# A change to a kernel

A Trainium2 kernel in raw Bass. Each change is traced through the code before it is run; then its result is given, and at the end why.

## The inputs

From the reference program:

~~~python
kernel_name = 'mk_xattn_ffn_d4_seqx_r4_756ab0'
~~~

The reference program's inputs, by name, type and shape:

~~~text
x: float32 [16, 256, 256]
ctx_2048: float32 [16, 256, 512]
itok_Bx1_68_817: int32 [16, 1]
mask_BxS2_if0: int32 [16, 256]
mask_BxS2_ik0: int32 [16, 256]
mask_BxS2_fk1: float32 [16, 256]
L0_xattn_b: float32 [256]
L0_ffn_router_w: float32 [256, 8]
L0_ffn_w1: float32 [8, 256, 1024]
L0_ffn_w2: float32 [8, 1024, 256]
L0_ffn_bias: float32 [1, 1, 256]
L1_xattn_W_in: float32 [256, 256]
L1_xattn_b_in: float32 [256]
L1_xattn_g_res: float32 [256]
L1_xattn_g_init: float32 [512]
L1_ffn_gate_w: float32 [8, 256]
L1_ffn_w_gate: float32 [8, 256, 352]
L1_ffn_w_up: float32 [8, 256, 352]
L1_ffn_w_down: float32 [8, 352, 256]
L1_ffn_sw_gate: float32 [256, 352]
L1_ffn_sw_up: float32 [256, 352]
L1_ffn_sw_down: float32 [352, 256]
L1_ffn_shared_gate_w: float32 [1, 256]
L2_xattn_b: float32 [1]
L2_ffn_n1_w: float32 [256]
L2_ffn_n2_w: float32 [256]
L2_ffn_wq: float32 [256, 256]
L2_ffn_wk: float32 [256, 256]
L2_ffn_wv: float32 [256, 256]
L2_ffn_wo: float32 [256, 256]
L2_ffn_qn_w: float32 [16]
L2_ffn_kn_w: float32 [16]
L2_ffn_gate_w: float32 [4, 256]
L2_ffn_e0_up: float32 [512, 256]
L2_ffn_e0_down: float32 [256, 512]
L2_ffn_e1_w1: float32 [512, 256]
L2_ffn_e1_w2: float32 [512, 256]
L2_ffn_e1_down: float32 [256, 512]
L2_ffn_e2_l1: float32 [512, 256]
L2_ffn_e2_l2: float32 [512, 512]
L2_ffn_e2_l3: float32 [512, 512]
L2_ffn_e2_l4: float32 [256, 512]
L2_ffn_e3_down: float32 [256, 256]
L2_ffn_e3_up: float32 [512, 256]
L2_ffn_e3_out: float32 [256, 512]
L3_xattn_W_src: float32 [512, 512]
L3_xattn_b_src: float32 [512]
L3_xattn_W_tgt: float32 [256, 256]
L3_xattn_b_tgt: float32 [256]
L3_xattn_W_out: float32 [256, 512]
L3_xattn_b_out: float32 [256]
L3_ffn_weight: float32 [256, 256]
L3_ffn_bias: float32 [256]
~~~

## The kernel

This version passes the check below. Parts that the changes do not touch are left out, as marked.

~~~python
from contextlib import ExitStack
import numpy as np
import concourse.bass as bass
from concourse import mybir
P = 128
F32 = mybir.dt.float32
BF16 = mybir.dt.bfloat16
I32 = mybir.dt.int32
U32 = mybir.dt.uint32
ALU = mybir.AluOpType
ACT = mybir.ActivationFunctionType
AX = mybir.AxisListType
F16 = mybir.dt.float16
B, S, D = 16, 256, 256
DC = 512
NT = B * S // P
TB = S // P
KD = D // P
# ... lines 19 to 35 left out
def renew_semaphores(nc):
    nc.clear_and_free_semaphores(SPENT)
    SPENT.clear()
    nc.all_engine_barrier()
class Stage:
    def __init__(self, nc, name):
        self.nc, self.name, self.stack, self.sems = nc, name, ExitStack(), []
    def __enter__(self):
        self.stack.__enter__()
        return self
    def __exit__(self, *a):
        SPENT.extend(self.sems)
        return self.stack.__exit__(*a)
    def sb(self, name, shape, dt=F32):
        return self.stack.enter_context(self.nc.sbuf_tensor(f"{self.name}_{name}", shape, dt))
    def ps(self, name, shape=(P, 512), dt=F32):
        return self.stack.enter_context(self.nc.psum_tensor(f"{self.name}_{name}", list(shape), dt))
    def sem(self, name):
        s = self.nc.alloc_semaphore(name=f"{self.name}_{name}")
        self.sems.append(s)
        return s
# ... lines 57 to 59 left out
    NQ = 4
    GQ = NT // NQ
    def __init__(self, nc, g, src, out, kind="ln", scale=1.0, gain=None, turned=None,
                 live=None, fetch=(), halved=True, given=None, by_act=False, finish=None):
        self.by_act, self.finish = by_act, finish
        self.given = given
        self.live, self.fetch = live, fetch
        self.halved = halved and gain is None
        self.nc, self.g, self.src, self.out, self.kind, self.scale = nc, g, src, out, kind, scale
        self.gain, self.turned = gain, turned
        self.double = kind in ("ln_rms", "ln_rms2")
# ... lines 71 to 77 left out
        self.stats_done, self.mv_done, self.step = st.sem("n_stats_done"), st.sem("n_mv_done"), st.sem("n_step")
        self.root_in = [st.sem(f"n_root_in{i}") for i in range(2)]
        self.roots = [st.sem(f"n_roots{i}") for i in range(2)]
# ... lines 81 to 95 left out
    def then(self, dve, m):
        m.then_inc(self.step, 1)
        self.n += 1
        dve.wait_ge(self.step, self.n)
    def rooted(self, eng, q, which=0):
# ... lines 101 to 188 left out
    def on_vector(self, dve, before=lambda dve, q: None, after=lambda dve: None):
# ... lines 190 to 239 left out
    def on_pool(self, pool, before=lambda pool, q: None):
# ... lines 241 to 263 left out
        for dst, src in self.fetch:
# ... lines 265 to 315 left out
def norm_stage(nc, name, norm):
    with Stage(nc, name) as st:
        norm.place(st)
        with nc.Block() as block:
            @block.sync
            def _(sp):
                norm.on_sync(sp)
            @block.vector
            def _(dve):
                norm.on_vector(dve)
            @block.gpsimd
            def _(pool):
                norm.on_pool(pool)
            @block.tensor
            def _(pe):
                norm.on_tensor(pe)
            @block.scalar
            def _(act):
                norm.on_scalar(act)
def attention_stage(nc, g, name, heads, kv, q_res, out_res, keys=None, causal=False, clears=(), moments=None):
    dh = D // heads
    rows = 1024 // heads
# ... lines 338 to 341 left out
    HALF = heads // 2
# ... lines 343 to 345 left out
    RING, VR, NPF = 6, 5, 3 * G
# ... lines 347 to 354 left out
    bias = None if keys is None else g.bias[keys]
    with Stage(nc, name) as st:
        kvb = st.sb("kv", [P, 2, TB, 2 * D])
# ... lines 358 to 362 left out
        mx = [st.sb(f"mx{i}", [P, TB, HALF], F16) for i in range(2)]
# ... lines 364 to 367 left out
        on = [st.sb(f"on{i}", [P, 2, TB, P // 2]) for i in range(2)]
# ... lines 369 to 383 left out
        scored, maxed = st.sem("scored"), st.sem("maxed")
# ... lines 385 to 493 left out
                def add(h):
                    b = h // 2
                    x = g.x[:, b * TB:(b + 1) * TB, h % 2 * P:h % 2 * P + P].rearrange("p u (s c) -> p s u c", s=2)
                    pool.wait_ge(o_mul, h + 1)
                    nc.gpsimd.tensor_tensor(out=x, in0=x, in1=on[h % 2][:, :, :, :], op=ALU.add).then_inc(o_done, 1)
# ... lines 499 to 736 left out
        loaded, iota_done, step = st.sem("loaded"), st.sem("iota_done"), st.sem("step")
        x_in, zeroed = [st.sem(f"x_in{q}") for q in range(4)], st.sem("zeroed")
        most_done, all_most = st.sem("most_done"), st.sem("all_most")
        moments = Moments(nc, g, g.x)
# ... lines 741 to 776 left out
                def then(m):
                    m.then_inc(step, 1)
                    n[0] += 1
                    dve.wait_ge(step, n[0])
# ... lines 781 to 810 left out
def turn_stage(nc, g, name, src, hi, lo, fetch=()):
    with Stage(nc, name) as st:
        ps = [st.ps(f"ps{i}", [P, KD, TB, P]) for i in range(4)]
        turned, hi_done, lo_done = st.sem("turned"), st.sem("hi_done"), st.sem("lo_done")
# ... lines 815 to 845 left out
def route_stage(nc, g, name, hi, lo, w, experts, c, kind, shared=False, to=None):
    E = experts
# ... lines 848 to 861 left out
        total, held, base = st.sb("total", [P, E]), st.sb("held", [P, E]), st.sb("base", [P, E])
# ... lines 863 to 868 left out
        consts, step = st.sem("consts"), st.sem("step")
# ... lines 870 to 913 left out
                def then(m):
                    m.then_inc(step, 1)
                    n[0] += 1
                    dve.wait_ge(step, n[0])
# ... lines 918 to 1023 left out
    def __init__(self, fin, fout, func, gated=False):
        self.kt = [(k, min(P, fin - k)) for k in range(0, fin, P)]
        self.chunks = [(f, min(P, fout - f)) for f in range(0, fout, P)]
        self.fin, self.fout, self.func, self.gated = fin, fout, func, gated
class Expert:
    def __init__(self, hidden, fout_from, loads):
        self.hidden, self.loads = hidden, loads
        self.down = Layer(hidden[-1].fout, D - fout_from, None)
        self.skip = fout_from
        self.mats = []
        for l in hidden:
            self.mats += [(l.fin, l.fout)] * (2 if l.gated else 1)
        self.mats.append((self.down.fin, self.down.fout))
        self.cols = sum(-(-a // P) * b for a, b in self.mats)
        self.n_chunks = 2 * sum(len(l.chunks) for l in hidden)
        self.n_units = 2 * (len(hidden) + 1)
class Unit:
    def __init__(self, n, i, l, a, at, ready, free):
        self.n, self.i, self.l, self.a = n, i, l, a
        self.at, self.ready, self.free = at, ready, free
class Piece:
    def __init__(self, mat, slot, n, src, dst, cols, rows):
        self.mat, self.slot, self.n = mat, slot, n
        self.src, self.dst, self.cols, self.rows = src, dst, cols, rows
def experts_stage(nc, g, name, hi, lo, c, experts, rows_out=None, packed=None, send=None, bias=None, moments=None, pack=None, pour=None, raw=None):
    NSTG, CUT = 3, 512
# ... lines 1050 to 1056 left out
    STG = max(-(-a // P) * b for e in experts for a, b in e.mats)
    HALVES, BLKS = gt // 2, NE * tiles // gt
    RING = 4 if packed is None else 6
    DEPTH = gt if raw is None else 2
    NW = min(2 if packed is None else 4, NE)
    cols = [max(e.cols for e in experts[i::NW]) for i in range(NW)]
# ... lines 1063 to 1066 left out
        ex = experts[first]
# ... lines 1068 to 1099 left out
    for n, ex in enumerate(experts):
        at = 0
# ... lines 1102 to 1116 left out
    with Stage(nc, name) as st:
# ... lines 1118 to 1138 left out
            ident_set, turned, copied = st.sem("ident_set"), st.sem("turned"), st.sem("copied")
# ... lines 1140 to 1143 left out
        downed, added = st.sem("downed"), st.sem("added")
# ... lines 1145 to 1153 left out
            poured = st.sem("poured")
        if bias is not None:
            bias_sb, bias_in, biased = st.sb("bias", [P, D]), st.sem("bias_in"), st.sem("biased")
# ... lines 1157 to 1166 left out
        def place(ex, m):
            return sum(-(-a // P) * b for a, b in ex.mats[0:m])
# ... lines 1169 to 1177 left out
        with nc.Block() as block:
# ... lines 1179 to 1385 left out
            def _(dve):
# ... lines 1387 to 1397 left out
                for un in plan:
                    ex, a = experts[un.n], un.a
# ... lines 1400 to 1437 left out
                if moments is not None:
                    dve.wait_ge(added, NE * tiles)
                    moments.tile(dve, NT - 1)
                    moments.gather(dve, NT - 1)
class Moments:
    def __init__(self, nc, g, src, kind="ln", double=False):
        self.nc, self.g, self.src, self.kind, self.double = nc, g, src, kind, double
        self.stats, self.mv, self.sq, self.sq2, self.rstd, self.rstd2 = g.moments
        self.GQ = Norm.GQ
    def place(self, st):
        self.stats_done, self.mv_done, self.step = st.sem("m_stats_done"), st.sem("m_mv_done"), st.sem("m_step")
        self.root_in = [st.sem(f"m_root_in{i}") for i in range(2)]
        self.roots = [st.sem(f"m_roots{i}") for i in range(2)]
        self.n = 0
    def then(self, dve, m):
        m.then_inc(self.step, 1)
        self.n += 1
        dve.wait_ge(self.step, self.n)
# ... lines 1456 to 1477 left out
    def second(self, dve, q):
        nc, g = self.nc, self.quarter(q)
        dve.wait_ge(self.roots[0], q + 1)
# ... lines 1481 to 1484 left out
    def root(self, pool, q, which=0):
        g = self.quarter(q)
# ... lines 1487 to 1493 stand in the diff
        wh, wl = st.sb("wh", [P, KT, cols], F16), st.sb("wl", [P, KT, cols], F16)
        ps = [st.ps(f"ps{i}") for i in range(4)]
        w_scaled, w_hi, w_lo, multiplied, posted, prepared = (st.sem(n) for n in (
# ... lines 1497 to 1502 stand in the diff
                if gained:
                    act.wait_ge(w_scaled, KT)
                nc.scalar.activation(wh[:, :, :], wf[:, :, :], ACT.Copy, scale=WS).then_inc(w_hi, 1)
# ... lines 1506 to 1511 stand in the diff
                    prepare(pool, t).then_inc(prepared, 1)
                    if moments is not None and t % Norm.GQ == 7 and t // Norm.GQ:
                        moments.root(pool, t // Norm.GQ - 1)
                for q in range(Norm.NQ - 1 if moments is not None and prepare is None else 0):
                    moments.root(pool, q)
            @block.tensor
            def _(pe):
                pe.wait_ge(w_lo, 1)
                for t in range(NT):
                    if t >= 4:
                        pe.wait_ge(posted, t - 3)
                    q, total, at = 0, 3 * KT, 0
# ... lines 1524 to 1530 left out
                    m.then_inc(multiplied, 1)
            @block.vector
            def _(dve):
# ... lines 1534 to 1537 left out
                    dve.wait_ge(w_scaled, KT)
                if begin is not None:
                    begin(dve)
# ... lines 1541 to 1546 stand in the diff
                        dve.wait_ge(prepared, t + 1)
                    post(dve, t, ps[t % 4][:, 0:cols]).then_inc(posted, 1)
# ... lines 1549 to 1554 stand in the diff
                    moments.gather(dve, NT - 1)
def ready(st, mats, gain=None, vector=None, cols=None):
    rows = sum(m.shape[0] for m in mats)
    a, b = cols or (0, mats[0].shape[1])
    wf = st.sb("ready_w", [P, rows // P, b - a])
    fetch, at = [], 0
# ... lines 1561 to 1572 left out
def add_to(nc, x, a=0):
    def post(dve, t, ps):
        return nc.vector.scalar_tensor_tensor(x[:, t, a:D], ps, 1.0 / WS, x[:, t, a:D], ALU.mult, ALU.add)
    return post
class Depool:
    RING, GROUP = 8, 2
    def __init__(self, g, ctx, lens, gain, bias, out):
        self.g, self.ctx, self.lens_in, self.gain_src, self.bias_src, self.out = g, ctx, lens, gain, bias, out
    def place(self, st):
# ... lines 1582 to 1589 left out
        self.gain, self.bias = st.sb("p_gain", [P, D]), st.sb("p_bias", [P, D])
        self.cx = [st.sb(f"p_cx{i}", [P, TB, DC]) for i in range(self.RING)]
        self.squared = st.sb("p_squared", [P, DC], BF16)
        self.ss, self.rstd = st.sb("p_ss", [P, NT]), st.sb("p_rstd", [P, NT])
# ... lines 1594 to 1605 left out
        self.loaded, self.consts, self.step0 = st.sem("p_loaded"), st.sem("p_consts"), st.sem("p_step0")
        self.turned, self.power_set = st.sem("p_turned"), st.sem("p_power_set")
        self.cx_in = [st.sem(f"p_cx_in{i}") for i in range(self.RING)]
        self.hits, self.counted, self.taken = st.sem("p_hits"), st.sem("p_counted"), st.sem("p_taken")
        self.squares, self.means, self.roots = st.sem("p_squares"), st.sem("p_means"), st.sem("p_roots")
        self.u_done, self.stepped, self.copied = st.sem("p_u_done"), st.sem("p_stepped"), st.sem("p_copied")
# ... lines 1612 to 1713 left out
        def then(m):
            m.then_inc(self.step0, 1)
            n[0] += 1
            dve.wait_ge(self.step0, n[0])
# ... lines 1718 to 1781 left out
def qkv_stage(nc, g, name, hi, lo, wf, q_gain, k_gain, q, k_rows, kv, xin):
    HEADS, dh, QT, QN, AHEAD = 16, D // 16, 4, NT // 4, 3
    scale = dh ** -0.5
    with Stage(nc, name) as st:
# ... lines 1786 to 1788 left out
        sq = [st.sb(f"sq{i}", [P, 2 * D]) for i in range(2)]
# ... lines 1790 to 1794 left out
        row_set, a_done, v_done = st.sem("row_set"), st.sem("a_done"), st.sem("v_done")
        q_left, k_left, v_left = st.sem("q_left"), st.sem("k_left"), st.sem("v_left")
        squared, reduced, mean_set, rooted = st.sem("squared"), st.sem("reduced"), st.sem("mean_set"), st.sem("rooted")
        step, rt_set, k_done, q_done = st.sem("step"), st.sem("rt_set"), st.sem("k_done"), st.sem("q_done")
        k_kept = st.sem("k_kept")
        v_kept = [st.sem(f"v_kept{i}") for i in range(4)]
        with nc.Block() as block:
# ... lines 1802 to 1864 left out
            def _(pool):
                _, mean, _, _, rstd, _ = g.moments
# ... lines 1867 to 1877 left out
            def _(dve):
# ... lines 1879 to 1882 left out
                nc.vector.scalar_tensor_tensor(head_gain[0][:, :], head_gain[0][:, :], scale, head_gain[1][:, :],
                                               ALU.mult, ALU.mult).then_inc(row_set, 1)
                dve.wait_ge(row_set, 1)
                nc.vector.tensor_copy(q_row[:, :, :], head_gain[0][:, :].unsqueeze(1).to_broadcast([P, HEADS, dh])
                                      ).then_inc(row_set, 1)
                dve.wait_ge(row_set, 2)
                steps = [0]
                def then(m):
                    m.then_inc(step, 1)
                    steps[0] += 1
                    dve.wait_ge(step, steps[0])
                def mean(n):
# ... lines 1895 to 1898 left out
                def norm(n):
                    dve.wait_ge(rooted, n + 1)
# ... lines 1901 to 1912 left out
                for t in range(NT):
# ... lines 1914 to 1918 left out
                    nc.vector.tensor_reduce(ms[:, t, :], sq[t % 2][:, :].rearrange("p (h d) -> p h d", d=dh),
                                            AX.X, ALU.add).then_inc(reduced, 1)
                    if t % QT == QT - 1:
                        mean(t // QT)
# ... lines 1923 to 1966 stand in the diff
                pool.wait_ge(row_set, 2)
# ... lines 1968 to 1976 stand in the diff
                def then(m):
# ... lines 1978 to 1988 stand in the diff
                then(nc.vector.tensor_scalar(scl[:, :], inv[:, :], FP8_MAX, None, ALU.mult))
                for v, v_hi, v_lo in ((am, am_hi, am_lo), (scl, s_hi, s_lo)):
                    then(nc.vector.tensor_scalar(v_hi[:, :].bitcast(U32), v[:, :].bitcast(U32), 0xFFFFF000, None,
                                                 ALU.bitwise_and))
                    then(nc.vector.tensor_tensor(v_lo[:, :], v[:, :], v_hi[:, :], ALU.subtract))
                then(nc.vector.memset(left[:, :], FP8_MAX))
                for a, b in ((am_hi, s_hi), (am_hi, s_lo), (am_lo, s_hi), (am_lo, s_lo)):
# ... lines 1996 to 2036 stand in the diff
                pe.wait_ge(w_rounded, 1)
                for t in range(NT + 1):
                    if t < NT:
                        pe.wait_ge(rounded, t // GQ + 1)
                        if t >= 2:
                            pe.wait_ge(copied, t - 1)
                        for k in range(KD):
                            m = pe.transpose(T[t % 2][:, k, :], xq[t // GQ % 2][:, t % GQ, k * P:k * P + P],
                                             ident_b[:, :])
                        m.then_inc(turned, 1)
# ... lines 2047 to 2071 stand in the diff
                    act.wait_ge(turned, t + 1)
# ... lines 2073 to 2078 stand in the diff
        self.read_row = [own.sb(f"{name}_read{i}", [P, NT], I32) for i in range(2)]
        self.weight = [own.sb(f"{name}_weight{i}", [P, NT]) for i in range(2)]
        if blocks:
            self.weight_row = own.sb(f"{name}_weight_row", [P, BLOCKS], I32)
class Send:
    GQ = 4
    def __init__(self, xn, to, rows):
        self.xn, self.to, self.rows = xn, to, rows
    def place(self, st):
        self.parts = st.sb("parts", [P, NT, 2 * D], F16)
        self.s_hi, self.s_lo, self.sent = st.sem("s_hi"), st.sem("s_lo"), st.sem("sent")
# ... lines 2090 to 2093 left out
    def lo_parts(self, nc, dve):
        for t in range(0, NT, self.GQ):
            dve.wait_ge(self.s_hi, t // self.GQ + 1)
            nc.vector.tensor_tensor(self.parts[:, t:t + self.GQ, D:2 * D], self.xn[:, t:t + self.GQ, :],
                                    self.parts[:, t:t + self.GQ, 0:D], ALU.subtract).then_inc(self.s_lo, 1)
# ... lines 2099 to 2184 left out
    RING = 4
    def __init__(self, ctx, w, bias, out, mask):
        self.ctx, self.w, self.bias, self.out, self.mask = ctx, w, bias, out, mask
    def place(self, st, g):
        KC, N = DC // P, 2 * D
        self.g = g
        self.wf = st.sb("c_wf", [P, KC, N])
        self.wh, self.wl = st.sb("c_wh", [P, KC, N], F16), st.sb("c_wl", [P, KC, N], F16)
        self.bf, self.bh = st.sb("c_bf", [P, N]), st.sb("c_bh", [P, N], F16)
        self.brow, self.ones = st.sb("c_brow", [P, N], F16), st.sb("c_ones", [P, P], F16)
        self.scale = st.sb("c_scale", [P, NT])
        self.cb = [st.sb(f"c_cb{i}", [P, TB, DC]) for i in range(3)]
        self.hi = [st.sb(f"c_hi{i}", [P, KC, P], F16) for i in range(self.RING)]
        self.lo = [st.sb(f"c_lo{i}", [P, KC, P], F16) for i in range(self.RING)]
        self.kv = [st.sb(f"c_kv{i}", [P, N]) for i in range(4)]
        self.T = [st.ps(f"c_T{i}", [P, KC, P]) for i in range(2)]
        self.Q = [st.ps(f"c_Q{i}", [P, N]) for i in range(2)]
        self.b_zero, self.b_in, self.w_in = st.sem("c_b_zero"), st.sem("c_b_in"), st.sem("c_w_in")
        self.w_hi, self.ready = st.sem("c_w_hi"), st.sem("c_ready")
        self.ctx_in = [st.sem(f"c_ctx_in{i}") for i in range(3)]
        self.turned, self.hi_done, self.lo_done = st.sem("c_turned"), st.sem("c_hi_done"), st.sem("c_lo_done")
        self.multiplied, self.left = st.sem("c_multiplied"), st.sem("c_left")
        self.stored = [st.sem(f"c_stored{i}") for i in range(4)]
# ... lines 2208 to 2213 left out
        dst = self.out.rearrange("b (u p) n -> (b u) p n", p=P)
# ... lines 2215 to 2282 left out
    def weights(self, dve):
        nc = self.g.nc
        dve.wait_ge(self.w_hi, 1)
        nc.vector.scalar_tensor_tensor(self.wl[:, :, :], self.wf[:, :, :], WS, self.wh[:, :, :],
                                       ALU.mult, ALU.subtract).then_inc(self.ready, 1)
        dve.wait_ge(self.w_hi, 2)
        nc.vector.tensor_copy(self.brow[:, :], self.bh[:, :]).then_inc(self.b_zero, 1)
        dve.wait_ge(self.b_zero, 2)
        nc.vector.scalar_tensor_tensor(self.brow[32:64, :], self.bf[32:64, :], WS, self.bh[32:64, :],
                                       ALU.mult, ALU.subtract).then_inc(self.ready, 1)
# ... lines 2293 to 2296 left out
def combine_stage(nc, g, name, to, rows, norm, project=None, fetch=()):
# ... lines 2298 to 2301 left out
        added, fetched = st.sem("added"), st.sem("fetched")
# ... lines 2303 to 2378 left out
    def __init__(self, nc, packed, mats, loads, first, experts):
        self.nc, self.first = nc, first
        self.packed, self.mats, self.loads, self.experts = packed, mats, loads, experts
        self.places, self.cols = [], 0
        for a, b in mats:
            self.places.append(self.cols)
            self.cols += -(-a // P) * b
        self.n_dma = sum((a // P > 0) + (a % P > 0) for a, _ in mats)
    def place(self, st):
        self.wf = [st.sb(f"pk_wf{i}", [P, self.cols]) for i in range(2)]
        self.wp = [st.sb(f"pk_wp{i}", [P, 2 * self.cols], F16) for i in range(2)]
        self.w_in = [st.sem(f"pk_in{i}") for i in range(2)]
        self.stored = [st.sem(f"pk_stored{i}") for i in range(2)]
        self.w_hi, self.w_lo, self.zeroed = st.sem("pk_hi"), st.sem("pk_lo"), st.sem("pk_zeroed")
# ... lines 2393 to 2401 left out
        wf, w_in = self.wf[e % 2], self.w_in[e % 2]
        for (a, b), at, load in zip(self.mats, self.places, self.loads):
# ... lines 2404 to 2411 left out
        at = (self.first + e) * P
# ... lines 2413 to 2432 left out
        xn = st.sb("xn", [P, NT, D])
# ... lines 2434 to 2440 left out
def router_columns(st, router, shared=None):
    E = router.shape[1]
    w = st.sb("router", [P, KD, E + (shared is not None)])
    fetch = [(w[:, :, 0:E], router.rearrange("(k p) e -> p k e", p=P))]
# ... lines 2445 to 2447 left out
def capacity_layer(nc, g, io, deps):
    n_rows, rows = g.rows0.shape[0], g.rows0
    results = nc.dram_tensor("results0", (n_rows, D), F32).ap()
    to = g.to[0]
    with Stage(nc, "l0q") as tmp:
        xn = tmp.sb("xn", [P, NT, D])
# ... lines 2454 to 2462 left out
    ex = Expert([Layer(D, F0, ACT.Gelu_apprx_tanh)], 0, [at_expert(io["L0_ffn_w1"]), at_expert(io["L0_ffn_w2"])])
    experts_stage(nc, g, "l0e", None, None, None, [ex] * E0, rows_out=results,
                  bias=io["L0_ffn_bias"].rearrange("a b d -> (a b) d"), raw=rows)
    return results
def gated_layer(nc, g, io):
    n_rows, rows = g.rows1.shape[0], g.rows1
    results = nc.dram_tensor("results1", ((BLOCKS - 1) * BT, D), F32).ap()
    to = g.to[1]
    with Stage(nc, "l1q") as tmp:
        xn = tmp.sb("xn", [P, NT, D])
# ... lines 2473 to 2483 left out
    ex = Expert([Layer(D, F1, ACT.Silu, gated=True)], 0, [None] * 3)
# ... lines 2485 to 2487 left out
def self_layer(nc, g, io):
    MASKED = 64
    kv = nc.dram_tensor("self_kv", (B, S, 2 * D), F32).ap()
    with Stage(nc, "l2o") as outer:
        xin = outer.sb("xin", [P, NT, D])
        with Stage(nc, "l2i") as own:
            q = own.sb("q", [P, NT, D])
            with Stage(nc, "l2j") as tmp:
                k_all = tmp.sb("k", [P, NT, D])
                hi, lo = tmp.sb("hi", [P, KD, NT * P], F16), tmp.sb("lo", [P, KD, NT * P], F16)
                wf, gains = tmp.sb("wf", [P, KD, 3 * D]), tmp.sb("gains", [P, KD])
# ... lines 2499 to 2501 left out
                def gained(pool, fetched):
# ... lines 2503 to 2505 left out
                with nc.allow_non_contiguous_dma(reason="a small vector, turned once"):
                    norm_stage(nc, "l2m", Norm(nc, g, g.x, k_all, kind="ln_rms2", turned=(hi, lo), fetch=fetch,
                                               given=True, finish=gained))
                qkv_stage(nc, g, "l2q", hi, lo, wf, io["L2_ffn_qn_w"], io["L2_ffn_kn_w"], q, k_all, kv, xin)
            renew_semaphores(nc)
            attention_stage(nc, g, "l2s", 16, kv, q, q, causal=True)
            with Stage(nc, "l2f") as tmp:
                hi, lo = tmp.sb("hi", [P, KD, NT * P], F16), tmp.sb("lo", [P, KD, NT * P], F16)
                held, fetch = ready(tmp, [io["L2_ffn_wo"]], cols=(MASKED, D))
# ... lines 2515 to 2518 left out
        w, fetch = router_columns(outer, io["L2_ffn_gate_w"])
# ... lines 2520 to 2530 left out
        experts = [
            Expert([Layer(D, W, G)], MASKED, mats("e0_up", "e0_down")),
            Expert([Layer(D, W, ACT.Silu, gated=True)], MASKED, mats("e1_w1", "e1_w2", "e1_down")),
            Expert([Layer(D, W, G), Layer(W, W, G), Layer(W, W, G)], MASKED, mats("e2_l1", "e2_l2", "e2_l3", "e2_l4")),
# ... lines 2535 to 2544 stand in the diff
            q = tmp.sb("q", [P, NT, D])
            live = tmp.sb("live", [P, NT])
            def begin(dve):
                nc.vector.tensor_scalar(live[:, :], g.mask[:, :], (D // HEADS) ** -0.5, None, ALU.mult)
            def post(dve, t, ps):
                return nc.vector.scalar_tensor_tensor(q[:, t, :], ps, 1.0 / WS, held[2][:, :], ALU.mult, ALU.add)
            def finish(act, t):
                nc.scalar.activation(q[:, t, :], q[:, t, :], ACT.Copy, scale=live[:, t:t + 1])
            linear_stage(nc, g, "l3b", [(hi, lo, KD)], D, post, held, begin=begin, finish=finish)
            attention_stage(nc, g, "l3a", HEADS, kv, q, q, keys=2)
            with Stage(nc, "l3u") as up:
# ... lines 2556 to 2566 stand in the diff
        g.x = st.sb("x", [P, NT, D])
        g.ident = st.sb("ident", [P, P])
        g.mhalf = st.sb("mhalf", [P, NT])
        g.mask = st.sb("mask", [P, NT])
        g.bias = [(st.sb(f"bias_hi{i}", [P, NT], F16), st.sb(f"bias_lo{i}", [P, NT], F16)) for i in range(3)]
        g.live = st.sb("live", [P, 3, B])
        g.moments = [st.sb("m_stats", [P, NT, 6]), st.sb("m_mv", [P, NT, 2])]
        g.moments += [st.sb(n, [P, NT]) for n in ("m_sq", "m_sq2", "m_rstd", "m_rstd2")]
        g.rows0 = nc.dram_tensor("rows0", (2 * E0 * CAP, 2 * D), F16).ap()
        g.rows1 = nc.dram_tensor("rows1", (BLOCKS * BT, 2 * D), F16).ap()
        g.packed = nc.dram_tensor("packed", (E1 * P, 2 * sum(-(-a // P) * b for a, b in GATED_MATS)), F16).ap()
        g.to = [Dispatch(st, "first"), Dispatch(st, "second", blocks=True)]
        g.nc = nc
        proj_kv = nc.dram_tensor("proj_kv", (B, S, 2 * D), F32).ap()
        load_stage(nc, g, io)
        renew_semaphores(nc)
        with Stage(nc, "l0x") as own:
            xn = own.sb("xn", [P, NT, D])
# ... lines 2585 to 2587 left out
        renew_semaphores(nc)
        pooled = nc.dram_tensor("pooled", (B, S, D), F32).ap()
        results = capacity_layer(nc, g, io, pooled)
        renew_semaphores(nc)
        with Stage(nc, "l1x") as own:
            deps = own.sb("deps", [P, NT, D])
            held, fetch = ready(own, [io["L1_xattn_W_in"]], gain=io["L1_xattn_g_res"])
            hi, lo = own.sb("hi", [P, KD, NT * P], F16), own.sb("lo", [P, KD, NT * P], F16)
            with Stage(nc, "l1y") as tmp:
                xn = tmp.sb("xn", [P, NT, D])
# ... lines 2598 to 2600 left out
            def prepare(pool, t):
# ... lines 2602 to 2604 left out
        renew_semaphores(nc)
        results = gated_layer(nc, g, io)
        renew_semaphores(nc)
        with Stage(nc, "l2x") as own:
            xn = own.sb("xn", [P, NT, D])
            combine_stage(nc, g, "l2n", g.to[1], results, Norm(nc, g, g.x, xn, scale=32 ** -0.5, live=1, halved=False),
                          Project(io["ctx_2048"], io["L3_xattn_W_src"], io["L3_xattn_b_src"], proj_kv, g.mask))
            attention_stage(nc, g, "l2a", 8, io["ctx_2048"], xn, None, keys=1,
                            moments=Moments(nc, g, g.x, double=True))
# ... lines 2614 to 2625 stand in the diff
        a[name] = np.ascontiguousarray(a[name].T)
    return a
TURNED = ["L1_xattn_W_in", "L1_ffn_gate_w", "L1_ffn_shared_gate_w", "L2_ffn_wq", "L2_ffn_wk", "L2_ffn_wv",
# ... lines 2629 to 2632 left out
def declare(nc, inputs):
    arrays, io = {}, {}
    for name, a in laid_out(inputs).items():
        arrays[f"in_{name}"] = a
        io[name] = nc.dram_tensor(f"in_{name}", a.shape, mybir.dt.from_np(a.dtype), kind="ExternalInput").ap()
# ... lines 2638 to 2643 left out
    arrays, io, out = declare(nc, inputs)
# ... lines 2645 to 2647 left out
~~~

## The check

Each version is built for the chip and then run in the instruction-level simulator with its race detector on. The run must end, and the outputs must be finite and agree with the reference within bounds. A version can fail by a data race, a semaphore race, a deadlock, NaN or inf, wrong values, a read of memory that it has not written, or a refusal by the build. The simulator fills memory that was never written with NaN and refuses most reads of bytes that still belong to an earlier tile. The race detector takes semaphore waits and drains, with what follows from them, as order. Queue order serves between TensorE's matmuls and transposes, except in the row-tile case below; on another engine it does not order a compute instruction's write after an earlier compute instruction's read, whatever the distance. It also counts as data races, when nothing orders them, two engines on one PSUM bank and 32-partition quadrant, reads included; two matmuls from different row tiles of one tiling mode into one bank and quadrant; and two Pool instructions in which different Q7 cores both read or both write the same 16 partitions, the cores being counted from each operand's start partition. A wait on an engine's compute instruction covers its earlier compute instructions. Most reads of SBUF or PSUM bytes last written under another tensor's name are refused, padding included.

## Change 1, to the kernel above

~~~diff
--- before.py
+++ after.py
@@ -1487,7 +1487,8 @@
         pool.wait_ge(self.root_in[which], q + 1)
         self.nc.gpsimd.tensor_tensor(out=(self.rstd, self.rstd2)[which][:, g], in0=(self.sq, self.sq2)[which][:, g],
                                      in1=self.g.mhalf[:, 0:self.GQ], op=ALU.pow).then_inc(self.roots[which], 1)
-def linear_stage(nc, g, name, parts, cols, post, held, gained=False, begin=None, prepare=None, finish=None, moments=None):
+def linear_stage(nc, g, name, parts, cols, post, held, gained=False, begin=None, prepare=None, finish=None, moments=None,
+                 late=None):
     wf, gain_sb, vec = held
     KT = sum(w for _, _, w in parts)
     with Stage(nc, name) as st:
@@ -1497,6 +1498,8 @@
             "w_scaled", "w_hi", "w_lo", "multiplied", "posted", "prepared"))
         if moments is not None:
             moments.place(st)
+        if late is not None:
+            late.place(st, moments)
         with nc.Block() as block:
             @block.scalar
             def _(act):
@@ -1506,6 +1509,8 @@
                 for t in range(NT if finish is not None else 0):
                     act.wait_ge(posted, t + 1)
                     finish(act, t)
+                for q in range(Norm.NQ - 1 if late is not None else 0):
+                    late.apply(act, q)
             @block.gpsimd
             def _(pool):
                 for t in range(NT if prepare is not None else 0):
@@ -1541,6 +1546,8 @@
                 dve.wait_ge(w_hi, 1)
                 nc.vector.scalar_tensor_tensor(wl[:, :, :], wf[:, :, :], WS, wh[:, :, :], ALU.mult, ALU.subtract
                                                ).then_inc(w_lo, 1)
+                if late is not None:
+                    late.weights(dve)
                 for t in range(NT):
                     dve.wait_ge(multiplied, t + 1)
                     if prepare is not None:
@@ -1549,6 +1556,10 @@
                     if moments is not None and t:
                         dve.wait_ge(posted, t)
                         moments.tile(dve, t - 1)
+                    if late is not None and t % Norm.GQ == 4 and t >= Norm.GQ:
+                        late.offset(dve, t // Norm.GQ - 1)
+                    if late is not None and t % Norm.GQ == 7 and t >= Norm.GQ:
+                        late.maximum(dve, t // Norm.GQ - 1)
                 if moments is not None:
                     dve.wait_ge(posted, NT)
                     moments.tile(dve, NT - 1)
@@ -1923,44 +1934,80 @@
                     if t % QT == 1 and t >= QT:
                         norm(t // QT - 1)
                 norm(QN - 1)
-def fp8_stage(nc, g, io, xn, out):
-    GQ = 8
+class LateNorm:
+    def __init__(self, nc, g, xn, wf, mx):
+        self.nc, self.g, self.xn, self.wf, self.mx = nc, g, xn, wf, mx
+        _, self.mean, _, _, self.rstd, _ = g.moments
+    def place(self, st, moments):
+        self.roots = moments.roots[0]
+        self.off = st.sb("late_off", [P, NT])
+        self.off_set, self.applied, self.largest = (st.sem(n) for n in ("late_off_set", "late_applied", "late_largest"))
+    def weights(self, dve):
+        self.nc.vector.tensor_reduce(self.mx[:, 5:6], self.wf[:, :, :].rearrange("p t d -> p (t d)"), AX.X, ALU.max,
+                                     apply_absolute_value=True).then_inc(self.largest, 1)
+    def offset(self, dve, q):
+        v = slice(q * Norm.GQ, (q + 1) * Norm.GQ)
+        dve.wait_ge(self.roots, q + 1)
+        self.nc.vector.scalar_tensor_tensor(self.off[:, v], self.mean[:, v, 0], -1.0, self.rstd[:, v], ALU.mult, ALU.mult
+                                            ).then_inc(self.off_set, 1)
+    def apply(self, act, q):
+        act.wait_ge(self.off_set, q + 1)
+        for t in range(q * Norm.GQ, (q + 1) * Norm.GQ):
+            self.nc.scalar.activation(self.xn[:, t, :], self.g.x[:, t, :], ACT.Identity, bias=self.off[:, t:t + 1],
+                                      scale=self.rstd[:, t:t + 1]).then_inc(self.applied, 1)
+    def maximum(self, dve, q):
+        dve.wait_ge(self.applied, (q + 1) * Norm.GQ)
+        self.nc.vector.tensor_reduce(self.mx[:, q:q + 1],
+                                     self.xn[:, q * Norm.GQ:(q + 1) * Norm.GQ, :].rearrange("p t d -> p (t d)"),
+                                     AX.X, ALU.max, apply_absolute_value=True).then_inc(self.largest, 1)
+def fp8_stage(nc, g, xn, wf, bias, mx, out):
+    GQ, RING = 8, 4
+    LAST = NT - GQ
+    _, mean, sq, _, rstd, _ = g.moments
+    def by_vector(t):
+        return t % 4 == 3 if t < LAST else t % 2 == 1
+    def vector_tiles(t):
+        return sum(by_vector(v) for v in range(t + 1))
+    def scalar_tiles(t):
+        return t + 1 - vector_tiles(t)
     with Stage(nc, "fp8") as st:
-        wf, wq = st.sb("wf", [P, KD, D]), st.sb("wq", [P, KD, D], BF16)
-        bias = st.sb("bias", [P, D])
-        mx, amax, am = (st.sb(n, [P, 2]) for n in ("mx", "amax", "am"))
+        wq = st.sb("wq", [P, KD, D], BF16)
+        off = st.sb("off", [P, GQ // 2])
+        mx2, amax, am = (st.sb(n, [P, 2]) for n in ("mx2", "amax", "am"))
         scl, inv, left, part, am_hi, am_lo, s_hi, s_lo = (st.sb(n, [P, 2]) for n in (
             "scl", "inv", "left", "part", "am_hi", "am_lo", "s_hi", "s_lo"))
         unscale = st.sb("unscale", [P, 1])
         yw, ew = st.sb("yw", [P, KD, D]), st.sb("ew", [P, KD, D])
         y = [st.sb(f"y{i}", [P, GQ, D]) for i in range(2)]
-        ex = [st.sb(f"ex{i}", [P, GQ, D]) for i in range(1)]
+        ex = st.sb("ex", [P, GQ, D])
         xq = [st.sb(f"xq{i}", [P, GQ, D], BF16) for i in range(2)]
         xqT = [st.sb(f"xqT{i}", [P, KD, P], BF16) for i in range(2)]
+        z = [st.sb(f"z{i}", [P, D]) for i in range(RING)]
         ident_b = st.sb("ident_b", [P, P], BF16)
         T = [st.ps(f"T{i}", [P, KD, P], BF16) for i in range(2)]
-        Y = [st.ps(f"Y{i}") for i in range(2)]
-        loaded, maxed, all_max, ident_set = st.sem("loaded"), st.sem("maxed"), st.sem("all_max"), st.sem("ident_set")
-        step, rounded, turned, copied, multiplied, added = (st.sem(n) for n in (
-            "step", "rounded", "turned", "copied", "multiplied", "added"))
+        Y = [st.ps(f"Y{i}") for i in range(RING)]
+        rooted, off_set, applied, maxed, all_max = (st.sem(n) for n in ("rooted", "off_set", "applied", "maxed", "all_max"))
+        step, rounded, turned, copied, multiplied, ident_set = (st.sem(n) for n in (
+            "step", "rounded", "turned", "copied", "multiplied", "ident_set"))
+        added, unscaled, poured = st.sem("added"), st.sem("unscaled"), st.sem("poured")
         w_rounded, stored = st.sem("w_rounded"), st.sem("stored")
         pick, rows = st.sb("pick", [P, P], BF16), st.sb("rows", [P, D], BF16)
         part_b = st.sb("part_b", [P, D], BF16)
-        row_set = st.sem("row_set")
+        row_set, bias_step, unscale_set = st.sem("row_set"), st.sem("bias_step"), st.sem("unscale_set")
         scl_set, scaled = st.sem("scl_set"), st.sem("scaled")
         with nc.Block() as block:
             @block.sync
             def _(sp):
-                sp.dma_start(wf[:, :, :], io["L3_ffn_weight"].rearrange("(k p) f -> p k f", p=P)).then_inc(loaded, 16)
-                sp.dma_start(bias[:, :], io["L3_ffn_bias"].rearrange("(o d) -> o d", o=1).to_broadcast([P, D])
-                             ).then_inc(loaded, 16)
                 o = out.rearrange("b (t p) d -> p (b t) d", p=P)
                 for t in range(0, NT, GQ):
-                    sp.wait_ge(added, t + GQ)
+                    sp.wait_ge(added, vector_tiles(t + GQ - 1))
+                    sp.wait_ge(poured, scalar_tiles(t + GQ - 1))
                     sp.dma_start(o[:, t:t + GQ, :], g.x[:, t:t + GQ, :]).then_inc(stored, 16)
                 sp.wait_ge(stored, NT // GQ * 16)
             @block.gpsimd
             def _(pool):
+                nc.gpsimd.tensor_tensor(out=rstd[:, LAST:NT], in0=sq[:, LAST:NT], in1=g.mhalf[:, 0:GQ], op=ALU.pow
+                                        ).then_inc(rooted, 1)
                 nc.gpsimd.tensor_copy(ident_b[:, :], g.ident[:, :]).then_inc(ident_set, 1)
                 nc.gpsimd.memset(pick[:, :], 0.0).then_inc(row_set, 1)
                 nc.gpsimd.memset(rows[:, :], 0.0).then_inc(row_set, 1)
@@ -1968,9 +2015,28 @@
                 for r in range(3):
                     nc.gpsimd.memset(pick[32 * r:32 * r + 1, :], 1.0).then_inc(row_set, 1)
                     pool.wait_ge(row_set, 3 + r)
-                pool.wait_ge(maxed, 2)
-                nc.gpsimd.partition_all_reduce(amax[:, :], mx[:, :], P, bass.bass_isa.ReduceOp.max
+                pool.wait_ge(maxed, 3)
+                nc.gpsimd.partition_all_reduce(amax[:, :], mx2[:, :], P, bass.bass_isa.ReduceOp.max
                                                ).then_inc(all_max, 1)
+                pool.wait_ge(scl_set, 1)
+                for i in range(2):
+                    nc.gpsimd.tensor_scalar(bias[:, :], bias[:, :], scl[:, i:i + 1], None, ALU.mult
+                                            ).then_inc(bias_step, 1)
+                    pool.wait_ge(bias_step, i + 1)
+                for r in range(3):
+                    at = slice(32 * r, 32 * r + 1)
+                    nc.gpsimd.tensor_copy(part_b[:, :], bias[:, :]).then_inc(bias_step, 1)
+                    pool.wait_ge(bias_step, 3 * r + 3)
+                    nc.gpsimd.tensor_copy(rows[at, :], part_b[at, :]).then_inc(bias_step, 1)
+                    nc.gpsimd.tensor_tensor(out=bias[:, :], in0=bias[:, :], in1=part_b[:, :], op=ALU.subtract
+                                            ).then_inc(bias_step, 1)
+                    pool.wait_ge(bias_step, 3 * r + 5)
+                for t in range(NT):
+                    if not by_vector(t):
+                        n = scalar_tiles(t)
+                        pool.wait_ge(unscaled, n)
+                        nc.gpsimd.tensor_tensor(out=g.x[:, t, :], in0=g.x[:, t, :], in1=z[(n - 1) % RING][:, :],
+                                                op=ALU.add).then_inc(poured, 1)
             @block.vector
             def _(dve):
                 n = [0]
@@ -1978,11 +2044,22 @@
                     m.then_inc(step, 1)
                     n[0] += 1
                     dve.wait_ge(step, n[0])
-                nc.vector.tensor_reduce(mx[:, 0:1], xn[:, :, :].rearrange("p t d -> p (t d)"), AX.X, ALU.max,
-                                        apply_absolute_value=True).then_inc(maxed, 1)
-                dve.wait_ge(loaded, 32)
-                nc.vector.tensor_reduce(mx[:, 1:2], wf[:, :, :].rearrange("p t d -> p (t d)"), AX.X, ALU.max,
-                                        apply_absolute_value=True).then_inc(maxed, 1)
+                nc.vector.tensor_copy(mx2[:, 1:2], mx[:, 5:6]).then_inc(maxed, 1)
+                dve.wait_ge(rooted, 1)
+                nc.vector.scalar_tensor_tensor(off[:, :], mean[:, LAST + GQ // 2:NT, 0], -1.0,
+                                               rstd[:, LAST + GQ // 2:NT], ALU.mult, ALU.mult).then_inc(off_set, 1)
+                for t in range(LAST, LAST + GQ // 2):
+                    m = nc.vector.tensor_scalar(xn[:, t, :], g.x[:, t, :], mean[:, t, 0:1], rstd[:, t:t + 1],
+                                                ALU.subtract, ALU.mult)
+                m.then_inc(step, 1)
+                n[0] += 1
+                dve.wait_ge(step, n[0])
+                nc.vector.tensor_reduce(mx[:, 3:4], xn[:, LAST:LAST + GQ // 2, :].rearrange("p t d -> p (t d)"), AX.X,
+                                        ALU.max, apply_absolute_value=True).then_inc(maxed, 1)
+                dve.wait_ge(applied, 1)
+                then(nc.vector.tensor_reduce(mx[:, 4:5], xn[:, LAST + GQ // 2:NT, :].rearrange("p t d -> p (t d)"),
+                                             AX.X, ALU.max, apply_absolute_value=True))
+                nc.vector.tensor_reduce(mx2[:, 0:1], mx[:, 0:5], AX.X, ALU.max).then_inc(maxed, 1)
                 dve.wait_ge(all_max, 1)
                 then(nc.vector.tensor_scalar(am[:, :], amax[:, :], 1e-12, None, ALU.max))
                 then(nc.vector.reciprocal(inv[:, :], am[:, :]))
@@ -1996,41 +2073,39 @@
                     then(nc.vector.tensor_tensor(part[:, :], a[:, :], b[:, :], ALU.mult))
                     then(nc.vector.tensor_tensor(left[:, :], left[:, :], part[:, :], ALU.subtract))
                 then(nc.vector.tensor_tensor(left[:, :], left[:, :], inv[:, :], ALU.mult))
-                then(nc.vector.tensor_tensor(scl[:, :], scl[:, :], left[:, :], ALU.add))
-                nc.vector.reciprocal(inv[:, :], scl[:, :]).then_inc(scl_set, 1)
+                nc.vector.tensor_tensor(scl[:, :], scl[:, :], left[:, :], ALU.add).then_inc(scl_set, 1)
                 dve.wait_ge(scl_set, 1)
-                then(nc.vector.tensor_tensor(unscale[:, :], inv[:, 0:1], inv[:, 1:2], ALU.mult))
-                def rounds(dst, v, e):
+                def exponents(v, e):
                     then(nc.vector.tensor_scalar(e.bitcast(U32), v.bitcast(U32), 0x7F800000, None, ALU.bitwise_and))
                     then(nc.vector.tensor_scalar(e, e, 2.0 ** -6, 1.5 * 2.0 ** 20, ALU.max, ALU.mult))
+                def rounds(dst, v, e):
                     then(nc.vector.tensor_tensor(v, v, e, ALU.add))
                     return nc.vector.tensor_tensor(dst, v, e, ALU.subtract)
                 then(nc.vector.tensor_scalar(yw[:, :, :], wf[:, :, :], scl[:, 1:2], None, ALU.mult))
+                exponents(yw[:, :, :], ew[:, :, :])
                 rounds(wq[:, :, :], yw[:, :, :], ew[:, :, :]).then_inc(w_rounded, 1)
-                then(nc.vector.tensor_scalar(bias[:, :], bias[:, :], scl[:, 0:1], scl[:, 1:2], ALU.mult, ALU.mult))
-                dve.wait_ge(row_set, 5)
-                for r in range(3):
-                    at = slice(32 * r, 32 * r + 1)
-                    then(nc.vector.tensor_copy(part_b[:, :], bias[:, :]))
-                    then(nc.vector.tensor_copy(rows[at, :], part_b[at, :]))
-                    then(nc.vector.tensor_tensor(bias[:, :], bias[:, :], part_b[:, :], ALU.subtract))
-                nc.vector.memset(left[:, :], 0.0).then_inc(row_set, 1)
+                then(nc.vector.reciprocal(inv[:, :], scl[:, :]))
+                nc.vector.tensor_tensor(unscale[:, :], inv[:, 0:1], inv[:, 1:2], ALU.mult).then_inc(unscale_set, 1)
                 def add(t):
                     dve.wait_ge(multiplied, t + 1)
-                    nc.vector.scalar_tensor_tensor(g.x[:, t, :], Y[t % 2][:, 0:D], unscale[:, 0:1], g.x[:, t, :],
+                    nc.vector.scalar_tensor_tensor(g.x[:, t, :], Y[t % RING][:, 0:D], unscale[:, 0:1], g.x[:, t, :],
                                                    ALU.mult, ALU.add).then_inc(added, 1)
+                dve.wait_ge(unscale_set, 1)
                 for q in range(NT // GQ):
                     if q:
                         dve.wait_ge(rounded, q)
+                    dve.wait_ge(scaled, q + 1)
+                    exponents(y[q % 2][:, :, :], ex[:, :, :])
+                    if q:
+                        add((q - 1) * GQ + 3)
                     if q >= 2:
                         dve.wait_ge(turned, (q - 1) * GQ)
-                    dve.wait_ge(scaled, q + 1)
-                    rounds(xq[q % 2][:, :, :], y[q % 2][:, :, :], ex[0][:, :, :]).then_inc(rounded, 1)
+                    rounds(xq[q % 2][:, :, :], y[q % 2][:, :, :], ex[:, :, :]).then_inc(rounded, 1)
                     if q:
-                        for t in range((q - 1) * GQ, q * GQ):
-                            add(t)
-                for t in range(NT - GQ, NT):
-                    add(t)
+                        add((q - 1) * GQ + 7)
+                for t in range(LAST, NT):
+                    if by_vector(t):
+                        add(t)
             @block.tensor
             def _(pe):
                 pe.wait_ge(ident_set, 1)
@@ -2047,25 +2122,44 @@
                     if t:
                         b = t - 1
                         pe.wait_ge(copied, b + 1)
-                        if b >= 2:
-                            pe.wait_ge(added, b - 1)
+                        if b >= RING and by_vector(b - RING):
+                            pe.wait_ge(added, vector_tiles(b - RING))
+                        elif b >= RING:
+                            pe.wait_ge(unscaled, scalar_tiles(b - RING))
                         if b == 0:
-                            pe.wait_ge(row_set, 6)
-                        pe.matmul(Y[b % 2][:, 0:D], pick[:, :], rows[:, :], start=True, stop=False)
+                            pe.wait_ge(row_set, 5)
+                            pe.wait_ge(bias_step, 11)
+                        pe.matmul(Y[b % RING][:, 0:D], pick[:, :], rows[:, :], start=True, stop=False)
                         for k in range(KD):
-                            m = pe.matmul(Y[b % 2][:, 0:D], xqT[b % 2][:, k, :], wq[:, k, :], start=False,
+                            m = pe.matmul(Y[b % RING][:, 0:D], xqT[b % 2][:, k, :], wq[:, k, :], start=False,
                                           stop=(k == KD - 1))
                         m.then_inc(multiplied, 1)
             @block.scalar
             def _(act):
+                act.wait_ge(off_set, 1)
+                for t in range(LAST + GQ // 2, NT):
+                    i = t - LAST - GQ // 2
+                    m = nc.scalar.activation(xn[:, t, :], g.x[:, t, :], ACT.Identity, bias=off[:, i:i + 1],
+                                             scale=rstd[:, t:t + 1])
+                m.then_inc(applied, 1)
                 act.wait_ge(scl_set, 1)
                 def scale(q):
                     if q >= 2:
                         act.wait_ge(rounded, q - 1)
                     nc.scalar.activation(y[q % 2][:, :, :], xn[:, q * GQ:(q + 1) * GQ, :], ACT.Copy,
                                          scale=scl[:, 0:1]).then_inc(scaled, 1)
+                def leave(t):
+                    if t < 0 or by_vector(t):
+                        return
+                    n = scalar_tiles(t)
+                    act.wait_ge(multiplied, t + 1)
+                    if n > RING:
+                        act.wait_ge(poured, n - RING)
+                    nc.scalar.activation(z[(n - 1) % RING][:, :], Y[t % RING][:, 0:D], ACT.Copy, scale=unscale[:, 0:1]
+                                         ).then_inc(unscaled, 1)
                 scale(0)
                 scale(1)
+                act.wait_ge(unscale_set, 1)
                 for t in range(NT):
                     if t % GQ == 2 and 2 <= t // GQ + 2 < NT // GQ:
                         scale(t // GQ + 2)
@@ -2073,6 +2167,9 @@
                     if t >= 2:
                         act.wait_ge(multiplied, t - 1)
                     nc.scalar.activation(xqT[t % 2][:, :, :], T[t % 2][:, :, :], ACT.Copy).then_inc(copied, 1)
+                    leave(t - 2)
+                leave(NT - 2)
+                leave(NT - 1)
 class Dispatch:
     def __init__(self, own, name, blocks=False):
         self.write_row = [own.sb(f"{name}_write{i}", [P, NT], I32) for i in range(2)]
@@ -2535,10 +2632,11 @@
             Expert([Layer(D, D, G), Layer(D, W, G)], MASKED, mats("e3_down", "e3_up", "e3_out")),
         ]
         experts_stage(nc, g, "l2e", hi, lo, c, experts, moments=Moments(nc, g, g.x), pour=xin)
-def projected_layer(nc, g, io, kv):
+def projected_layer(nc, g, io, kv, out):
     HEADS = 8
     with Stage(nc, "l3o") as own:
         held, fetch = ready(own, [io["L3_xattn_W_tgt"]], vector=io["L3_xattn_b_tgt"])
+        last_w, last_b, largest = own.sb("last_w", [P, KD, D]), own.sb("last_b", [P, D]), own.sb("largest", [P, 6])
         hi, lo = split_input(nc, g, own, "l3i", fetch)
         renew_semaphores(nc)
         with Stage(nc, "l3q") as tmp:
@@ -2556,11 +2654,15 @@
                 uhi, ulo = up.sb("hi", [P, KD, NT * P], F16), up.sb("lo", [P, KD, NT * P], F16)
                 W = io["L3_xattn_W_out"]
                 held, fetch = ready(up, [W], vector=io["L3_xattn_b_out"])
+                fetch.append((last_w[:, :, :], io["L3_ffn_weight"].rearrange("(k p) f -> p k f", p=P)))
+                fetch.append((last_b[:, :], io["L3_ffn_bias"].rearrange("(o d) -> o d", o=1).to_broadcast([P, D])))
                 turn_stage(nc, g, "l3v", q, uhi, ulo, fetch)
                 def prepare(pool, t):
                     return nc.gpsimd.tensor_tensor(out=g.x[:, t, :], in0=g.x[:, t, :], in1=held[2][:, :], op=ALU.add)
                 linear_stage(nc, g, "l3w", [(hi, lo, KD), (uhi, ulo, KD)], D, add_to(nc, g.x), held, prepare=prepare,
-                             moments=Moments(nc, g, g.x))
+                             moments=Moments(nc, g, g.x), late=LateNorm(nc, g, q, last_w, largest))
+            renew_semaphores(nc)
+            fp8_stage(nc, g, q, last_w, last_b, largest, out)
 def build(nc, io, out):
     g = Shared()
     with Stage(nc, "all") as st:
@@ -2614,12 +2716,7 @@
         renew_semaphores(nc)
         self_layer(nc, g, io)
         renew_semaphores(nc)
-        projected_layer(nc, g, io, proj_kv)
-        renew_semaphores(nc)
-        with Stage(nc, "l3f") as own:
-            xn = own.sb("xn", [P, NT, D])
-            norm_stage(nc, "l3g", Norm(nc, g, g.x, xn, given=True))
-            fp8_stage(nc, g, io, xn, out)
+        projected_layer(nc, g, io, proj_kv, out)
 def laid_out(inputs):
     a = {k: np.ascontiguousarray(v) for k, v in inputs.items()}
     for name in TURNED:
~~~

### Trace

1. Hunks in order.
- `linear_stage` gains `late`: `place`, `apply` on ScalarE, `weights`, `offset` and `maximum` on VectorE.
- New `LateNorm`: `late_off`, semaphores `off_set`, `applied`, `largest`; writes `xn` (= `q`) and `mx` columns 0 to 2 and 5.
- `fp8_stage`: takes `wf`, `bias`, `mx` from outside; adds `off`, `mx2`, `z[0..3]`, `Y[0..3]`, semaphores `rooted`, `off_set`, `applied`, `unscaled`, `poured`, `bias_step`, `unscale_set`.
- Pool: last-quarter `pow`, bias split, adds of `z`.
- Vector: last-quarter norm, maxima, `rounds` split into `exponents` and `rounds`, fewer `add` calls.
- Tensor: `Y` ring of 4, new waits. Scalar: `Identity` norm and `leave`.
- `projected_layer`: `last_w`, `last_b`, `largest`, two fetches, `fp8_stage` call; stage `l3f` leaves `build`.

2. Constants. NT = 32, `Norm.GQ` = 8, LAST = 24, RING = 4. Vector tiles: 3, 7, 11, 15, 19, 23, 25, 27, 29, 31 (10). Scalar tiles: 22. PSUM: two `T` of 512 bytes per partition and four `Y` banks, at most 6 banks of 8.

3. `linear_stage` chain. `late.offset(q)` runs at t = 12, 20, 28 for q = 0, 1, 2 and waits `roots >= q + 1`. With `prepare` set, Pool calls `moments.root(pool, t // 8 - 1)` at t = 15, 23, 31, after `prepare(t)`, and it waits `root_in >= q + 1`. Does Vector at t = 12 starve Pool? `prepare` as printed has no wait, so Pool reaches t = 15 alone and needs only `root_in` for quarter 0. That increment sits in `Moments.tile`/`gather`, which are left out, as is any wait ahead of `prepare`. The printed lines show no cycle.

4. `apply` and `maximum`. `act.wait_ge(self.off_set, q + 1)` follows `roots`, so `rstd` is ordered. `g.x` of quarter q was posted by Vector before `offset`, and the wait covers those instructions. `maximum` at t = 15, 23, 31 waits `applied >= 8, 16, 24`. `q` was last read by `turn_stage`, an earlier block. `xn` is `q` under its own name, so no foreign bytes are read.

5. Pool bias chain. The two `tensor_scalar` give `bias_step` 1 and 2. r = 0: copy 3, wait 3, then 4 and 5, wait 5. r = 1: 6, wait 6, wait 8. r = 2: 9, wait 9, wait 11. The subtract writes `bias` after the copy that read it, closed by `wait_ge(bias_step, 3 * r + 3)`. The next write of `part_b` follows wait `3 * r + 5`. PE waits 11 and `row_set` 5; five increments remain. Do the unwaited neighbours clash across Q7 cores? `tensor_copy(rows[at], part_b[at])` for r = 1 starts at partition 32, so counted from its start core 0 reads partitions 32 to 47 of `part_b`. The next instruction, `tensor_tensor(out=bias[:, :], ..., in1=part_b[:, :])`, starts at partition 0, so core 2 reads partitions 32 to 47 of `part_b`. No wait stands between the two: `pool.wait_ge(bias_step, 3 * r + 5)` comes after both. The check counts two Pool instructions in which different cores both read the same 16 partitions as a data race. r = 0 has core 0 in both; r = 1 and r = 2 (partition 64, core 0 against core 4) meet the rule. The Trainium skill, GPSIMD Engine Reference, states that consecutive Pool instructions are no barrier between cores. In the old code this loop ran on VectorE with `then` after each instruction. This is a data race.

6. `maxed`. Three increments, all from Vector: the copy, the `mx[:, 3:4]` reduce, the `mx2[:, 0:1]` reduce. Pool waits 3, the total. The final reduce reads `mx[:, 3:4]`, whose producer precedes the `then(...)` reduce; a wait on that instruction covers earlier ones. Columns 0 to 2 and 5 come from the earlier stage, behind `renew_semaphores`. All of `mx[:, 0:5]` is written.

7. Last quarter. `sq[:, 24:32]` and `mean` come from `moments.tile` and `moments.gather`, bodies left out. Vector normalises tiles 24 to 27 after `rooted`; Scalar 28 to 31 after `off_set`. Scalar's `scale` reads `xn` after `scl_set`, which follows both. Later writes of `g.x` follow `multiplied`, downstream of `scl_set`.

8. `inv`. `reciprocal(inv, scl)` overwrites `inv`, last read by `then(tensor_tensor(left, left, inv))`, which was waited. `unscale` is read by Vector and Scalar after `unscale_set`. The removed `memset(left)` took only the sixth `row_set` with it.

9. `ex` and `y`. `exponents` for q writes `ex` after `rounded >= q`. `scale(q + 2)` waits `rounded >= q + 1` before rewriting `y[q % 2]`. `xq[q % 2]` waits `turned >= (q - 1) * 8`. These orders hold.

10. Deadlock, first trips. Scalar at t = 2 calls `scale(2)`, needing `rounded >= 1`; Vector gives it without any `add`. Vector q = 1: `add(3)` needs `multiplied >= 4`. PE multiplies b = 3 in trip t = 4, needing `rounded` 1, `copied` 4; b < 4 has no ring wait. Then `rounds`, `rounded` = 2, `add(7)` needs `multiplied >= 8`. PE does b = 7 in trip t = 8 after the transposes that need `rounded >= 2`, already given; b = 7 waits `added >= 1`, given by `add(3)`. b = 4 waits `unscaled >= 1`, from `leave(0)` at Scalar t = 2.

11. Middle and last trips. Scalar t = 10 calls `scale(3)`, needing `rounded >= 2`. Vector q = 2 needs `scaled` 3, then `add(11)`; b = 11 waits `added >= 2` from `add(7)`. q = 3: `add(19)`, `rounded` = 4, `add(23)`; b = 23 runs in trip 24, needing `rounded` 4 and `added >= 5`. Tail: b = 29 waits `added >= 7` from `add(25)`; b = 31 waits 8. `leave(b - 4)` runs at Scalar t = b - 2, ahead of the copy of b. No cycle appears.

12. `z` and `Y` rings. `leave` with n > 4 waits `poured >= n - 4`; Pool waits `unscaled >= n`. Each `Y` bank has one reader per tile, and PE waits for it before `start=True`. Stores wait (`added`, `poured`) = (2, 6), (4, 12), (6, 18), (10, 22), matching step 2.

13. Space. `xn` of 32 KiB in `l3f` goes, while `hi`, `lo` (32 KiB) stay live, plus about 7 KiB of new buffers. The total cannot be formed from the printed lines.

14. Weighing. The counts, rings and waits close. The one fault in the printed lines is step 5: the single-partition `rows` copy and the full-width subtract read the same partitions of `part_b` from different cores at r = 1, with no wait between, on every schedule. It is reached provided the left-out `Moments` lines give `root_in` in time. The forecast is a data race on Pool.

Verdict before the run: it fails with a data race (chance of passing: 17 in 100).

### Result

The version failed with a data race.

~~~text
RaceCondition: Serialization hazard (Pool instruction with Q7 core 0 reading SBUF partitions 32-47 then Pool instruction with Q7 core 2 reading SBUF partitions 32-47): the earlier instruction is Pool instruction #1458 and engine Pool is only synchronized with Pool instructions through #1457 when the current instruction issues; two Q7 cores both reading, or both writing, the same 16 SBUF partitions at the same time can corrupt data and hang the Pool engine (seen on trn2 hardware). Make the Pool engine wait for the earlier instruction's completion before it issues the current one.
Earlier instruction:
I-46073 :  PL TensorCopy wait:S[fp8_bias_step]>=6 out=[dt.bfloat16@fp8_rows_set+8192:[[256, 1], [1, 256]]] in=[dt.bfloat16@fp8_part_b_set+8192:[[256, 1], [1, 256]]]  update:S[fp8_bias_step]++1
Current instruction:
I-46074 :  PL TensorTensor out=[dt.float32@l3o_last_b_set:[[256, 128], [1, 256]]] in=[dt.float32@l3o_last_b_set:[[256, 128], [1, 256]], dt.bfloat16@fp8_part_b_set:[[256, 128], [1, 256]]] op=AluOpType.subtract  update:S[fp8_bias_step]++1
~~~

## Trying a fix

Step 5 found it: #1458 is the r = 1 `rows[at, :]` copy, after `fp8_bias_step` >= 6, on core 0; the subtract uses core 2 on partitions 32-47 of `part_b`. A wait at `3 * r + 4` between them is required and also cures r = 2.

~~~diff
--- before.py
+++ after.py
@@ -2029,4 +2029,5 @@
                     pool.wait_ge(bias_step, 3 * r + 3)
                     nc.gpsimd.tensor_copy(rows[at, :], part_b[at, :]).then_inc(bias_step, 1)
+                    pool.wait_ge(bias_step, 3 * r + 4)
                     nc.gpsimd.tensor_tensor(out=bias[:, :], in0=bias[:, :], in1=part_b[:, :], op=ALU.subtract
                                             ).then_inc(bias_step, 1)
~~~

The copies raise `bias_step` to 4, 7 and 10, exactly the new thresholds, so each subtract issues after its row copy has completed. The total stays 11 and PE's wait is unchanged. Pool waits only on its own earlier instruction, so no cycle arises, and no space is added. The one-row `pick` memsets are already separated by waits. The remaining risk is a later fault in the `z` and `Y` rings, which steps 10 to 12 found sound. Chance of passing: 88 in 100.

The patched version passed the check.

The run confirms that the wait at `3 * r + 4` removes the fault and that the version passes in the simulator; it was not run on a chip. The patch cures the fault. At r = 0 it orders more than the core rule needs, since core 0 serves that group in both instructions. It gives up the overlap of row copy and subtract in each trip; the rest of the change stays. The printed lines show no other such pair.

## Why change 1 failed

The rule that decides the case comes from the check: Q7 cores are counted from each operand's start partition, and two Pool instructions in which different cores both read, or both write, the same 16 partitions need a completion wait or a drain between them. In the earlier kernel the loop ran on VectorE, with `then` after each instruction, so the rule did not apply there. The message says such reads can corrupt data and hang Pool on trn2.

The trace in hindsight. Step 5 decided it, and its `bias_step` counts recount correctly. It did not name the write side of the same pair: at r = 1 and r = 2 core 0 writes `rows` and core 2 or core 4 writes `bias` in that same group of 16 partitions. The same wait orders both.

Step 3 has one false clause: "left out, as is any wait ahead of `prepare`". The Pool block's loop head and `prepare(pool, t)` call are both printed, with no wait between.

Steps 3 and 7 rested on the left-out `Moments.tile` and `gather`, and step 13 could not total the space. The build was accepted and the run reached `fp8_stage`, which settles space and `root_in`. The patched version's pass supports the ring and deadlock counts in the simulator only.

To carry over. When a chain moves from VectorE to Pool, check every two Pool instructions with no completion wait or drain between them, neighbours or not, whose operands cover the same 16 partitions but start at different partitions, read against read and write against write included, whether or not they share a tensor.
